# A change to a kernel

A Trainium2 kernel in raw Bass. Each change is traced through the code before it is run; then its result is given, and at the end why.

## The inputs

The reference program's inputs, by name, type and shape:

~~~text
x: float32 [4, 512, 128]
ctx_1024: float32 [4, 77, 128]
mask_Bx1xSx1_fk0: float32 [4, 1, 512, 1]
L0_attn_W_attn: float32 [128, 256]
L0_attn_W_k2: float32 [128, 128]
L0_attn_W_proj: float32 [128, 128]
L0_xattn_gamma_x: float32 [128]
L0_xattn_beta_x: float32 [128]
L0_xattn_gamma_l: float32 [128]
L0_xattn_beta_l: float32 [128]
L0_xattn_Wq: float32 [128, 512]
L0_xattn_Wkv: float32 [128, 1024]
L0_xattn_Wo: float32 [512, 128]
L0_ffn_sim_matrix: float32 [128, 16]
L0_ffn_gates: float32 [16]
L0_ffn_q_proj: float32 [16, 128, 64]
L0_ffn_k_proj: float32 [16, 128, 64]
L0_ffn_v_proj: float32 [16, 128, 64]
L0_ffn_o_proj: float32 [16, 64, 128]
L1_attn_WQ: float32 [128, 128]
L1_attn_WK: float32 [128, 128]
L1_attn_WV: float32 [128, 128]
L1_attn_WO: float32 [128, 128]
L1_xattn_wq_w: float32 [128, 128]
L1_xattn_wq_b: float32 [128]
L1_xattn_wk_w: float32 [128, 128]
L1_xattn_wk_b: float32 [128]
L1_xattn_wv_w: float32 [128, 128]
L1_xattn_wv_b: float32 [128]
L1_xattn_out_w: float32 [128, 128]
L1_xattn_out_b: float32 [128]
L1_ffn_Wg_s: float32 [256, 128]
L1_ffn_Wu_s: float32 [256, 128]
L1_ffn_Wd_s: float32 [128, 256]
L1_ffn_Wg: float32 [8, 256, 128]
L1_ffn_Wu: float32 [8, 256, 128]
L1_ffn_Wd: float32 [8, 128, 256]
L1_ffn_Wr: float32 [8, 128]
L1_ffn_rb: float32 [8]
L2_attn_W_value: float32 [128, 128]
L2_attn_b_value: float32 [128]
L2_attn_W_off: float32 [128, 128]
L2_attn_b_off: float32 [128]
L2_attn_W_attn: float32 [128, 64]
L2_attn_b_attn: float32 [64]
L2_attn_W_out: float32 [128, 128]
L2_attn_b_out: float32 [128]
L2_attn_W_proj: float32 [128, 128]
L2_attn_b_proj: float32 [128]
L2_xattn_wq: float32 [128, 128]
L2_xattn_bq: float32 [128]
L2_xattn_wk: float32 [128, 128]
L2_xattn_bk: float32 [128]
L2_xattn_wv: float32 [128, 128]
L2_xattn_bv: float32 [128]
L2_xattn_wo: float32 [128, 128]
L2_xattn_bo: float32 [128]
L2_ffn_w_q: float32 [2048, 128]
L2_ffn_keys: float32 [8, 32, 2, 128]
L2_ffn_expert_down: float32 [1024, 128]
L2_ffn_expert_up: float32 [1024, 128]
L2_ffn_norm_w: float32 [128]
L3_attn_Wq: float32 [128, 128]
L3_attn_bq: float32 [128]
L3_attn_Wk: float32 [128, 128]
L3_attn_bk: float32 [128]
L3_attn_Wv: float32 [128, 128]
L3_attn_bv: float32 [128]
L3_xattn_Wq: float32 [128, 1024]
L3_xattn_Wk: float32 [128, 1024]
L3_xattn_Wv: float32 [128, 1024]
L3_xattn_Wk_ip: float32 [128, 1024]
L3_xattn_Wv_ip: float32 [128, 1024]
L3_xattn_Wo: float32 [1024, 128]
L3_xattn_bo: float32 [128]
L3_ffn_w_gate: float32 [352, 128]
L3_ffn_w_up: float32 [352, 128]
L3_ffn_w_down: float32 [128, 352]
~~~

## The kernel

This version passes the check below. Parts that the changes do not touch are left out, as marked.

~~~python
from contextlib import ExitStack, contextmanager
from dataclasses import dataclass
from typing import Callable, Optional
import numpy as np
import concourse.bass as bass
from concourse import mybir
F32 = mybir.dt.float32
BF16 = mybir.dt.bfloat16
I32 = mybir.dt.int32
ALU = mybir.AluOpType
ACT = mybir.ActivationFunctionType
AX_X = mybir.AxisListType.X
P = 128
B, T, D = 4, 512, 128
TJ = T // P
# ... lines 16 to 18 left out
STREAMS = 2
# ... lines 20 to 26 left out
HEADS8, HD8 = 16, 8
def host_constants():
    c = {}
    c["ident"] = np.eye(P, dtype=np.float32)
    c["ones_rows"] = np.ones((3, HEADS8 // 2 * T), np.float32).astype(mybir.dt.np(BF16))
    selmax = np.zeros((P, HEADS8 // 2, P), np.float32)
    for p in range(P):
        g = (p % 64 if p % 64 < 24 else p % 32) // 3
        if g < HEADS8 // 2:
            selmax[p, g, :] = 1
    c["selmax"] = selmax.astype(mybir.dt.np(BF16))
    mask = np.zeros((P, T), np.float32)
    mask[:, T - P:] = np.where(np.tril(np.ones((P, P))) > 0, 0.0, -1e30)
    c["causal"] = mask
    c["strict_upper"] = np.triu(np.ones((P, P), np.float32), 1)
    c["headblock"] = np.kron(np.eye(HEADS8, dtype=np.float32), np.ones((HD8, HD8), np.float32))
    c["quadcol"] = np.kron(np.eye(4, dtype=np.float32), np.ones((32, 1), np.float32))
    c["quadhalf"] = 0.5 * c["quadcol"]
    selhead = np.zeros((P, 4, 4, LC), np.float32)
    for q in range(4):
        for g in range(4):
            selhead[32 * q + 3 * g:32 * q + 3 * g + 3, q, g, :] = 1
    c["selhead"] = selhead.astype(mybir.dt.np(BF16))
    c["headcol4"] = np.tile(np.kron(np.eye(4, dtype=np.float32), np.ones((HD8, 1), np.float32)), (4, 1))
    ang = np.arange(T)[None, :] * (10000.0 ** (-2.0 * np.arange(HD8 // 2) / HD8))[:, None]
    c["cos8"] = np.tile(np.repeat(np.cos(ang), 2, axis=0), (HEADS8, 1)).astype(np.float32)
    c["sin8"] = np.tile(np.repeat(np.sin(ang), 2, axis=0), (HEADS8, 1)).astype(np.float32)
    rot = np.zeros((P, P), np.float32)
# ... lines 55 to 58 left out
    ang = np.arange(LC)[None, :] * (1.0 / 10000.0 ** (np.arange(0, 64, 2) / 64.0))[:, None]
    c["cos64"] = np.tile(np.cos(ang), (4, 1)).astype(np.float32)
    c["sin64"] = np.tile(np.sin(ang), (4, 1)).astype(np.float32)
    rot = np.zeros((P, P), np.float32)
# ... lines 63 to 67 left out
    c["rows14"] = np.tile(np.arange(14, dtype=np.float32), (P, 1))
    c["refpos"] = (np.linspace(0.0, 1.0, T).astype(np.float32) - 0.5).reshape(TJ, P).T.copy()
    rep = np.zeros((16, 112), np.float32)
    hm = np.zeros((112, 2, P), np.float32)
# ... lines 72 to 117 left out
    I = 352
# ... lines 119 to 150 left out
    return np.concatenate(columns, axis=1), places
# ... lines 152 to 161 left out
        self.sem, self.base = sem, base
# ... lines 163 to 165 left out
class Program:
    span: float
    tensor: Optional[Callable] = None
    scalar: Optional[Callable] = None
    vector: Optional[Callable] = None
    gpsimd: Optional[Callable] = None
    sync: Optional[Callable] = None
# ... lines 173 to 179 left out
class Stream:
    def __init__(self, nc, index, shared, banks, semaphores):
        self.nc, self.index, self.w = nc, index, shared
        self.bank = banks
        self.semaphores, self.levels, self.next_signal = semaphores, [0] * len(semaphores), 0
        self.n_tiles = 0
    def signals(self, **totals):
        out = []
        for total in totals.values():
            i = self.next_signal % len(self.semaphores)
            self.next_signal += 1
            out.append(Signal(self.semaphores[i], self.levels[i]))
# ... lines 192 to 217 left out
def weave(tracks):
    heads = []
    for i, steps in enumerate(tracks):
        t = next(steps, None)
        if t is not None:
            heads.append((t, i, steps))
    while heads:
# ... lines 225 to 227 left out
        after = next(steps, None)
        if after is not None:
            assert after >= t - 1e-6, (t, after)
            heads.append((after, i, steps))
def fetch_batch(s, t, x, batch, free):
    x_loaded, mask_loaded, moe_loaded = s.load_signals(3)
    s.fetched, s.moe_loaded = (x_loaded(32), mask_loaded(16)), moe_loaded(16)
    def sync(sp):
        yield 0
        if free is not None:
            sp.wait_ge(*free)
        sp.dma_start(x[:], t["x"][batch].rearrange("(j p) d -> p j d", p=P)).then_inc(x_loaded.sem, 16)
        sp.dma_start(s.ctx[0:LC, :], t["ctx_1024"][batch]).then_inc(x_loaded.sem, 16)
        sp.dma_start(s.mask_rows[0:TJ, :], t["mask_Bx1xSx1_fk0"][batch].rearrange("o (j p) e -> (o j) (p e)", p=P)).then_inc(mask_loaded.sem, 16)
        sp.dma_start(s.buffer[:, 0:t["moe"].shape[1]], t["moe"]).then_inc(moe_loaded.sem, 16)
    return Program(0.0, sync=sync)
def turn_batch(s, t, x, batch, free):
    s.new_stage()
    cleared, turned, xT_ready, mask_ready = s.signals(cleared=1, turned=2, xT_ready=1, mask_ready=1)
# ... lines 247 to 249 left out
    s.x_ready, s.xT_ready, s.rest_loaded = x_loaded, xT_ready(1), rest_loaded(32)
    bank = s.bank
    def sync(sp):
        yield 0
        sp.wait_ge(*cleared(1))
        y = t["x"][batch]
        sp.dma_start(s.x_next[:, 0:TJ - 1, :], y[1:T - P + 1, :].rearrange("(j p) d -> p j d", p=P)).then_inc(rest_loaded.sem, 16)
        sp.dma_start(s.x_next[0:P - 1, TJ - 1, :], y[T - P + 1:T, :]).then_inc(rest_loaded.sem, 16)
    def vector(v):
        yield 0
        if free is not None:
            v.wait_ge(*free)
        v.memset(s.x_next[96:P, TJ - 1, :], 0.0).then_inc(cleared.sem, 1)
    def tensor(pe):
# ... lines 264 to 267 left out
        pe.transpose(bank[1][:, 0:LC], s.ctx[0:LC, :], s.w["ident"][0:LC, 0:LC]).then_inc(turned.sem, 1)
        yield 6
        pe.wait_ge(*mask_loaded)
        pe.transpose(bank[2][:, 0:TJ], s.mask_rows[0:TJ, :], s.w["ident"][0:TJ, 0:TJ]).then_inc(turned.sem, 1)
    def scalar(a):
        yield 4
        a.wait_ge(*turned(1))
        a.copy(s.ctxT[:], bank[1][:, 0:LC])
        a.copy(s.xT[:], bank[0][:]).then_inc(xT_ready.sem, 1)
        yield 7
        a.wait_ge(*turned(2))
        a.copy(s.mask[:], bank[2][:, 0:TJ]).then_inc(mask_ready.sem, 1)
    s.mask_ready = mask_ready(1)
    return Program(8.0, tensor=tensor, scalar=scalar, vector=vector, sync=sync)
def add_norm(s, branch, branch_ready, out=None):
    chain, var_ready, eps_added, rstd_ready, x_ready, turned, xT_ready, stored = s.signals(
        chain=1 + TJ, var_ready=TJ, eps_added=1, rstd_ready=1, x_ready=TJ, turned=1 if out is None else 0, xT_ready=1 if out is None else 0, stored=16 if out is not None else 0)
    x = s.x
    res, stats, mv, ve, rstd = s.res, s.stats, s.mv, s.ve, s.rstd
    bank = s.bank
    s.x_ready, s.xT_ready = x_ready(TJ), xT_ready(1)
    def vector(v):
        yield 0
        v.wait_ge(*branch_ready)
        v.tensor_tensor(res[:], x[:], branch, ALU.add).then_inc(chain.sem, 1)
        v.wait_ge(*chain(1))
        for j in range(TJ):
            v.bn_stats(stats[:, j, :], res[:, j, :]).then_inc(chain.sem, 1)
        v.wait_ge(*chain(1 + TJ))
        for j in range(TJ):
            v.bn_aggr(mv[:, j, :], stats[:, j, :]).then_inc(var_ready.sem, 1)
        yield 4
        v.wait_ge(*rstd_ready(1))
        for j in range(TJ):
            v.tensor_scalar(x[:, j, :], res[:, j, :], mv[:, j, 0:1], rstd[:, j:j + 1],
                            ALU.subtract, ALU.mult).then_inc(x_ready.sem, 1)
    def gpsimd(g):
        yield 2
        g.wait_ge(*var_ready(TJ))
        g.tensor_scalar(ve[:], mv[:, :, 1], EPS, None, ALU.add).then_inc(eps_added.sem, 1)
        g.wait_ge(*eps_added(1))
        g.tensor_tensor(rstd[:], ve[:], s.minus_half[:, 0:TJ], ALU.pow).then_inc(rstd_ready.sem, 1)
    def tensor(pe):
        yield 5
        for j in range(TJ):
            pe.wait_ge(*x_ready(j + 1))
            mm = pe.transpose(bank[0][:, j * P:(j + 1) * P], x[:, j, :], s.w["ident"][:])
        mm.then_inc(turned.sem, 1)
    def scalar(a):
        yield 6
        a.wait_ge(*turned(1))
        a.copy(s.xT[:], bank[0][:]).then_inc(xT_ready.sem, 1)
    def store(sp):
        yield 5
        sp.wait_ge(*x_ready(TJ))
        sp.dma_start(out, x[:]).then_inc(stored.sem, 16)
        yield 7
        sp.wait_ge(*stored(16))
    if out is not None:
        return Program(7.0, vector=vector, gpsimd=gpsimd, sync=store)
    return Program(7.0, vector=vector, gpsimd=gpsimd, tensor=tensor, scalar=scalar)
def attention8_plan(KC, T1, D1=0.7, D2=0.65):
    plan = []
    ring = []
    for i in range(HEADS8 // 2):
        ring += [("score", u) for u in range(2 * TJ * i, 2 * TJ * (i + 1))]
        if i == HEADS8 // 4:
            ring.append(("turn", 0))
    follow = {"score": "max", "turn": "rows"}
    for n, (kind, u) in enumerate(ring):
        at = T1 + D1 * n
        plan += [(at, kind, u), (at + 1.0, follow[kind], u)]
        if (kind, u) == ("score", HEADS8 * TJ // 2 - 1):
            plan.append((at + 1.0, "split", 0))
        if kind == "turn":
            plan.append((at + 1.6, "spread", 0))
# ... lines 344 to 347 left out
    for n in range(n_st):
        plan.append((T2 + D2 * n, "st", n))
        plan.append((T2 + D2 * n + 0.6, "exp", n))
        plan.append((T2 + D2 * n + 1.0, "select", n))
    for u in range(n_st // 4):
        at = T2 + D2 * (4 * u + 4) + 1.0
        plan.append((at, "pv", u))
# ... lines 355 to 359 left out
def attention8(s, wq, wk, wv, scale, causal=False, bq=None, bk=None, bv=None, rope=False, wo=None, first_wait=None):
    H, G, KC = HEADS8, HEADS8 // 4, TJ
# ... lines 362 to 364 left out
    x, x_ready, xT_ready = s.x, s.x_ready, s.xT_ready
    (qk_projected, v_projected, qk_biased, rotated, rope_chain, roped, keys_split, queries_split, keys_repeated, queries_repeated, v_ready, ring_ready,
     scores_read, chain, max_split, max_turned, max_copied, first_rows, last_rows, st_ready, exp_done, exp_masked, pv_done, out_copied, out_turned,
     att_ready, att_turned, attT_ready, branch_ready, ones_loaded, *pairs_loaded) = s.signals(
        qk_projected=2, v_projected=1 if wv is not None else 0, qk_biased=2, rotated=2 if rope else 0, rope_chain=4 if rope else 0,
        roped=2 if rope else 0, keys_split=4, queries_split=4, keys_repeated=2, queries_repeated=2, v_ready=1, ring_ready=len(ring) - 1, scores_read=H * TJ,
        chain=12 + G, max_split=2, max_turned=2, max_copied=2, first_rows=16 * 6, last_rows=16 * 6, st_ready=H * KC, exp_done=H * KC,
        exp_masked=H * KC if causal else 0, pv_done=G * KC, out_copied=G, out_turned=G, att_ready=G,
        att_turned=1 if wo is not None else 0, attT_ready=1 if wo is not None else 0, branch_ready=1 if wo is not None else 0,
        ones_loaded=32, **{f"pairs_loaded{n}": 64 * (b - a) for n, (a, b) in enumerate(PAIR_GROUPS)})
    s.new_stage()
    qk = s.tile("qk", [P, 2, T])
    under_PT = s.at
    rest = s.tile("rest", [P, 2, T])
    parts = s.tile("parts", [P, 2, SLOTS, T], BF16)
    s.at = under_PT
    PT = s.tile("PT", [P, 2, 4, T])
    QS = s.tile("QS", [P, H // 2, T], BF16)
    KS = s.tile("KS", [P, H // 2, T], BF16)
    mx = s.tile("mx", [P, TJ, H])
    nm16 = s.tile("nm16", [P, TJ, H], BF16)
    nm = s.tile("nm", [P, 2, TJ, 2, 3, H // 4])
    nmT = s.tile("nmT", [3 * H // 2, 2, T], BF16)
    rden = s.tile("rden", [P, TJ, 4])
    junk = rest
    attT, oT = qk[:, 0, :], qk[:, 1, :]
    bank, vaug = s.bank, s.vaug
    OUT = bank[3]
    scores = [(2 * i + o, j) for i in range(H // 2) for j in range(TJ) for o in range(2)]
    ST = {n: (n // (4 * KC), n // 4 % KC, n % 4) for n in range(4 * KC * G)}
    def q0_of(c):
        return c * P if causal else 0
    def stack(h, more=0):
        return slice(64 * (h % 2), 64 * (h % 2) + SLOTS * HD8 + more)
    counted = {step: n + 1 for n, step in enumerate(step for step in ring if step[0] != "turn")}
    def turn_bank(u):
        return bank[slot[("turn", 0)] % 4] if u == 0 else bank[3]
    def freed(n):
        kind, u = ring[n]
        return max_copied(u + 1) if kind == "turn" else scores_read(u + 1)
    def tensor(pe):
        yield 0
        pe.wait_ge(*xT_ready)
        if first_wait is not None:
# ... lines 409 to 411 left out
        if wv is not None:
            yield 1
            for c in range(KC):
                o = bank[2][:, c * P:(c + 1) * P]
                mm = pe.matmul(o, s.xT[:, c * P:(c + 1) * P], wv, start=True, stop=bv is None)
                if bv is not None:
# ... lines 418 to 424 left out
        yield T1
        pe.wait_ge(*v_ready(1))
        for t, kind, u in plan:
            yield t
            if (kind, u) in slot:
                n = slot[(kind, u)]
                if n >= 4:
                    pe.wait_ge(*freed(n - 4))
            if kind == "score":
                h, j = scores[u]
                for loaded, (first, last) in zip(pairs_loaded, PAIR_GROUPS):
                    if u == 2 * TJ * first:
                        pe.wait_ge(*loaded(64 * (last - first)))
                n_keys = (j + 1) * P if causal else T
                pe.matmul(bank[n % 4][:, 0:n_keys], QS[stack(h), h // 2, j * P:(j + 1) * P], KS[stack(h), h // 2, 0:n_keys],
                          start=True, stop=True, tile_position=(64 * (h % 2), 0)).then_inc(ring_ready.sem, 1)
            elif kind == "turn":
                pe.wait_ge(*max_split(u + 1))
                for j in range(TJ):
                    mm = pe.transpose(turn_bank(u)[0:3 * H // 2, j * P:(j + 1) * P], nm[:, u, j].rearrange("p o w g -> p (o w g)"), s.w["ident"][:])
                mm.then_inc(max_turned.sem, 1)
            elif kind == "st":
                g, c, i = ST[u]
                h = 4 * g + i
                if u == 0:
                    pe.wait_ge(*ones_loaded(32))
                    pe.wait_ge(*first_rows(96))
                    pe.wait_ge(*scores_read(H * TJ))
                if h == H // 2 and c == 0:
                    pe.wait_ge(*last_rows(96))
                if u >= 3:
                    pe.wait_ge(*exp_done(u - 2))
                pe.matmul(bank[u % 3][:, q0_of(c):T], KS[stack(h, 3), h // 2, c * P:(c + 1) * P], QS[stack(h, 3), h // 2, q0_of(c):T],
                          start=True, stop=True, tile_position=(64 * (h % 2), 0)).then_inc(st_ready.sem, 1)
            elif kind == "pv":
                g, c = u // KC, u % KC
                pe.wait_ge(*(exp_masked if causal else exp_done)(4 * u + 4))
# ... lines 462 to 465 left out
                for i in range(4):
                    mm = pe.matmul(OUT[32 * i:32 * i + 9, q0_of(c):T], vaug[:, c, 4 * g + i, :], PT[:, u % 2, i, q0_of(c):T],
                                   start=(c == 0), stop=(c == KC - 1), tile_position=(0, 32 * i), skip_group_check=True)
# ... lines 469 to 474 left out
        if wo is not None:
# ... lines 476 to 485 left out
    def sync(sp):
        yield T1 - 2
        for ready in (keys_split(4), queries_split(4), keys_repeated(2), queries_repeated(2)):
            sp.wait_ge(*ready)
        for loaded, (first, last) in zip(pairs_loaded, PAIR_GROUPS):
            for h in range(2 * first, 2 * last):
                for q, to in ((1, KS), (0, QS)):
                    sp.dma_start(to[stack(h), h // 2, :], parts[h * HD8:(h + 1) * HD8, q, :, :]).then_inc(loaded.sem, 16)
        for o in range(2):
            row = 64 * o + SLOTS * HD8
            sp.dma_start(KS[row:row + 3].rearrange("p i t -> p (i t)"), s.ones_rows).then_inc(ones_loaded.sem, 16)
        for t, kind, u in plan:
            yield t
            if kind == "spread":
                sp.wait_ge(*max_copied(u + 1))
                for o in range(2):
                    for w in range(3):
                        row = 64 * o + SLOTS * HD8 + w
                        at = 12 * o + 4 * w
                        sp.dma_start(QS[row:row + 1, 4 * u:4 * u + 4, :], nmT[at:at + 4, u, :]).then_inc((first_rows, last_rows)[u].sem, 16)
    def scalar(a):
# ... lines 507 to 516 left out
        else:
            a.wait_ge(*x_ready)
# ... lines 519 to 542 left out
        if wo is not None:
# ... lines 544 to 546 left out
    def split_up(eng, q, done):
        whole, left = qk[:, q, :], rest[:, q, :]
# ... lines 549 to 557 left out
    def gpsimd(g_):
# ... lines 559 to 562 left out
        if causal:
# ... lines 564 to 571 left out
    def vector(v):
        if rope:
            link = Chain(v, rope_chain)
            for q in (1, 0):
                yield 7 - 2 * q
                v.wait_ge(*rotated(2 - q))
                link(v.tensor_tensor(rest[:, q, :], bank[q][:], s.w["sin8"][:], ALU.mult))
                link(v.tensor_tensor(qk[:, q, :], qk[:, q, :], s.w["cos8"][:], ALU.mult))
                v.tensor_tensor(qk[:, q, :], qk[:, q, :], rest[:, q, :], ALU.add).then_inc(roped.sem, 1)
        yield T1 - 4
        v.wait_ge(*(roped if rope else qk_biased)(2))
        for _ in split_up(v, 0, queries_split):
            yield T1 - 3
        link = Chain(v, chain)
        for t, kind, u in plan:
            yield t
            if kind == "max":
                h, j = scores[u]
                n = slot[("score", u)]
                v.wait_ge(*ring_ready(counted[("score", u)]))
                if causal:
                    w = (j + 1) * P
                    if u >= 2:
                        v.wait_ge(*scores_read(u - 1))
                    v.tensor_tensor_reduce(junk[:, u % 2, 0:w], bank[n % 4][:, 0:w], s.w["causal"][:, T - w:T], 1.0, -3e38,
                                           ALU.add, ALU.max, mx[:, j, h:h + 1]).then_inc(scores_read.sem, 1)
                else:
                    v.tensor_reduce(mx[:, j, h:h + 1], bank[n % 4][:], AX_X, ALU.max).then_inc(scores_read.sem, 1)
            elif kind == "split":
                by_parity = lambda t_: t_.rearrange("p j (g o) -> p j o g", o=2)
                v.wait_ge(*scores_read(H * TJ // 2 * (u + 1)))
                heads = slice(H // 2 * u, H // 2 * (u + 1))
                m, m16 = mx[:, :, heads], nm16[:, :, heads]
                link(v.tensor_scalar(m, m, -1.0, None, ALU.mult))
                for w in range(3):
                    link(v.tensor_copy(m16, m))
                    ins = v.tensor_copy(nm[:, u, :, :, w, :], by_parity(m16))
                    if w < 2:
                        link(v.tensor_tensor(m, m, m16, ALU.subtract))
                ins.then_inc(max_split.sem, 1)
            elif kind == "att":
                v.wait_ge(*out_turned(u + 1))
# ... lines 614 to 619 left out
    span = end + (4 if wo is not None else 0.5)
    program = Program(span, tensor=tensor, scalar=scalar, vector=vector, gpsimd=gpsimd, sync=sync)
    return program, (branch_ready(1) if wo is not None else att_ready(G))
def project_out(s, attT, n_in, wo, ready, branch_ready, at, bo=None):
    def tensor(pe):
        yield at
        pe.wait_ge(*ready)
        for j in range(TJ):
            o = s.bank[3][:, j * P:(j + 1) * P]
            for i in range(n_in):
                mm = pe.matmul(o, attT[:, i, j * P:(j + 1) * P], wo[:, i, :], start=(i == 0), stop=(i == n_in - 1 and bo is None))
            if bo is not None:
# ... lines 632 to 636 left out
def l0_attn(s):
    scale = HD8 ** -0.5
    xT_ready, rest_loaded = s.xT_ready, s.rest_loaded
    attention, att_ready = attention8(s, s.w["wqk0"][:, 0:D], s.w["wqk0"][:, D:2 * D], None, scale, causal=True)
    G = HEADS8 // 4
# ... lines 642 to 658 left out
    bank = s.bank
# ... lines 660 to 671 left out
    def tensor(pe):
        yield 0
        pe.wait_ge(*xT_ready)
# ... lines 675 to 744 left out
    def gpsimd(g):
        yield 4
        g.wait_ge(*tanh_done(2))
        g.tensor_scalar(ka[:], ka[:], 0.5, 0.5, ALU.mult, ALU.add).then_inc(ka_ready.sem, 1)
        for i in range(G):
            g.tensor_scalar(kaG[:, i, :], kaT[:], s.w["quadhalf"][:, i:i + 1], s.w["quadhalf"][:, i:i + 1], ALU.mult, ALU.add).then_inc(kaT_ready.sem, 1)
    def vector(v):
# ... lines 752 to 764 left out
        for t, kind, u in plan:
# ... lines 766 to 772 left out
            elif kind == "add":
                v.wait_ge(*sums_turned(u + 1))
                heads = s.att[:, :, 4 * u * HD8:(4 * u + 4) * HD8].rearrange("p j (h d) -> p j h d", h=4)
                v.tensor_tensor(heads, heads, SUMS.rearrange("p (j h e) -> p j h e", j=TJ, h=4)[:, :, :, 0:HD8], ALU.add).then_inc(sums_added.sem, 1)
# ... lines 777 to 779 left out
        v.tensor_tensor(s.att[:, 1:TJ, :], s.att[:, 1:TJ, :], bank[3][:, P:T].rearrange("p (j d) -> p j d", d=P), ALU.add).then_inc(error_added.sem, 1)
# ... lines 781 to 783 left out
def attend64(s, H, qT, kT, tail_at, NK, values, chunks, wo, at, ready, bo=None):
    PAIRS, NC = H // 2, len(chunks)
    has_main = tail_at > 0
    S = 2 if has_main else 1
# ... lines 788 to 823 left out
    PT = s.tile("PT", [P, 2, 2, T])
    attT = qT
    bank = s.bank
    def tail_scores(n):
        return bank[n % 4][:, 0:TJ * LC].rearrange("p (j n) -> p j n", j=TJ)
    def tensor(pe):
        for t, kind, u in plan:
            yield t
            if kind == "score":
# ... lines 833 to 835 left out
                if u >= 4 and u % 2 == 0:
                    pe.wait_ge(*scores_read(u - 2))
# ... lines 838 to 851 left out
            elif kind == "st":
# ... lines 853 to 860 left out
                for o in range(2):
                    pe.matmul(bank[o][0:rows, :], s.w["selmax"][64 * o:64 * o + 3 * PAIRS, i, 0:rows], nmT[64 * o:64 * o + 3 * PAIRS, :],
                              start=False, stop=True, tile_position=(64 * o, 0)).then_inc(st_ready.sem, 1)
# ... lines 864 to 875 left out
    def scalar(a):
        for t, kind, u in plan:
            yield t
            if kind == "den":
                form, h, j = ring[u]
                a.wait_ge(*lows_ready(u + 1))
                if u >= 4:
                    a.wait_ge(*scores_read(u - 3))
                junk = PT[:, u // 2 % 2, u % 2, :]
# ... lines 885 to 890 left out
                ins.then_inc(scores_read.sem, 1)
# ... lines 892 to 894 left out
            elif kind == "log":
                a.wait_ge(*(total_ready(1) if has_main else scores_read(len(ring))))
# ... lines 897 to 907 left out
    def vector(v):
# ... lines 909 to 914 left out
        for t, kind, u in plan:
            yield t
            if kind == "max":
                form, h, j = ring[u]
                v.wait_ge(*scores_ready(u + 1))
                if form == "main":
                    v.tensor_reduce(low[:, 1, j, h:h + 1], bank[u % 4][:], AX_X, ALU.min).then_inc(lows_ready.sem, 1)
                else:
                    v.tensor_reduce(low[:, 0, :, h], tail_scores(u), AX_X, ALU.min).then_inc(lows_ready.sem, 1)
# ... lines 924 to 927 left out
            elif kind == "total":
                v.wait_ge(*scores_read(len(ring)))
                v.wait_ge(*factor_ready(1))
                link(v.tensor_tensor(gap[:], gap[:], den[:], ALU.mult))
                v.tensor_tensor(total[:], gap[:, 0], gap[:, 1], ALU.add).then_inc(total_ready.sem, 1)
# ... lines 933 to 945 left out
def l0_xattn(s):
    H = 8
    NK = LC + T
    x_ready, xT_ready = s.x_ready, s.xT_ready
# ... lines 950 to 962 left out
    (stats_ready, var_ready, eps_added, rstd_ready, normed, turned, scaled, projected, copied_a, copied_v, rope_parts) = s.signals(
        stats_ready=6, var_ready=5, eps_added=1, rstd_ready=1, normed=5, turned=2, scaled=2, projected=15, copied_a=8, copied_v=7,
        rope_parts=2)
    bank = s.bank
# ... lines 967 to 985 left out
    def tensor(pe):
        yield 6
        pe.wait_ge(*xT_ready)
        for i, (t_, n) in enumerate(toks):
# ... lines 990 to 992 left out
            if i >= 3:
                mm.then_inc(turned.sem, 1)
# ... lines 995 to 1017 left out
    def scalar(a):
        yield 7
        a.wait_ge(*turned(1))
        a.activation(lnT[:], bank[0][:], ACT.Identity, bias=s.w["bl"][:, 0:1], scale=s.w["gl"][:, 0:1]).then_inc(scaled.sem, 1)
        a.wait_ge(*turned(2))
# ... lines 1023 to 1027 left out
    def gpsimd(g):
        yield 3
        g.wait_ge(*var_ready(5))
        g.tensor_scalar(ve[:], mv[:, :, 1], EPS, None, ALU.add).then_inc(eps_added.sem, 1)
        g.wait_ge(*eps_added(1))
        g.tensor_tensor(rstd[:], ve[:], s.minus_half[:, 0:5], ALU.pow).then_inc(rstd_ready.sem, 1)
    def vector(v):
        yield 0
        v.wait_ge(*x_ready)
# ... lines 1037 to 1041 left out
        for i, (t_, n) in enumerate(toks):
            v.bn_aggr(mv[0:n, i, :], stats[0:n, i, :]).then_inc(var_ready.sem, 1)
        yield 5
        v.wait_ge(*rstd_ready(1))
# ... lines 1046 to 1048 left out
        for u in range(1, len(units), 2):
            yield T1 + D1 * u + 1.0
            v.wait_ge(*projected(u + 1))
            if units[u][0] == "rotate":
# ... lines 1053 to 1056 left out
                v.tensor_tensor(kT[:, :, T:NK], kT[:, :, T:NK], rotk[:], ALU.add).then_inc(copied_v.sem, 1)
# ... lines 1058 to 1064 left out
def l3_xattn(s):
    H = 16
    xT_ready, x_ready, loaded = s.xT_ready, s.x_ready, s.cross3_loaded
# ... lines 1068 to 1073 left out
    bank = s.bank
# ... lines 1075 to 1089 left out
    def tensor(pe):
        yield 0
        pe.wait_ge(*loaded)
        pe.wait_ge(*xT_ready)
# ... lines 1094 to 1119 left out
def attention8_context(s, wq, wk, wv, scale, bq, bk, bv, wo, bo, query_mask=None):
    H, G, nk = HEADS8, HEADS8 // 4, LC
    x_ready, xT_ready, mask_ready = s.x_ready, s.xT_ready, s.mask_ready
# ... lines 1123 to 1138 left out
    (projected, q_ready, keys_ready, v_ready, scores_ready, scores_read, chain, max_split, max_turned, max_copied, st_ready, exp_done, pv_done,
     out_copied, out_turned, att_ready, att_turned, attT_ready, branch_ready) = s.signals(
        projected=3, q_ready=1 + 4, keys_ready=1, v_ready=1, scores_ready=len(units), scores_read=len(units),
        chain=7 + G * (2 if query_mask is not None else 1), max_split=1, max_turned=1, max_copied=1, st_ready=H, exp_done=H, pv_done=G,
# ... lines 1143 to 1147 left out
    mx = s.tile("mx8", [P, TJ, H])
# ... lines 1149 to 1151 left out
    PT = s.tile("PT8", [P, 2, 4, T])
# ... lines 1153 to 1155 left out
    bank = s.bank
# ... lines 1157 to 1162 left out
    def tensor(pe):
        yield 0
        pe.wait_ge(*xT_ready)
# ... lines 1166 to 1173 left out
        for t, kind, u in plan:
            yield t
            if kind == "score":
                j, q = units[u]
                if u >= 4:
                    pe.wait_ge(*scores_read(u // 2 * 2 - 2))
                pe.matmul(score_bank(u), qG[half(q // 2), q, j * P:(j + 1) * P], keys[half(q // 2)].rearrange("p h n -> p (h n)"),
                          start=True, stop=True, tile_position=(64 * (q // 2), 0)).then_inc(scores_ready.sem, 1)
# ... lines 1182 to 1186 left out
            elif kind == "st":
# ... lines 1188 to 1191 left out
                for o in range(2):
                    pe.matmul(bank[o][0:nk, :], keys[half(o), u // 2, :], qG[half(o), u % 2 + 2 * o, :], start=True, stop=False,
                              tile_position=(64 * o, 0))
                for o in range(2):
                    pe.matmul(bank[o][0:nk, :], s.w["selhead"][half(o), u % 2 + 2 * o, u // 2, :], nmT[half(o), :], start=False, stop=True,
                              tile_position=(64 * o, 0)).then_inc(st_ready.sem, 1)
# ... lines 1198 to 1244 left out
    def vector(v):
# ... lines 1246 to 1248 left out
        v.wait_ge(*x_ready)
# ... lines 1250 to 1252 left out
        v.scalar_tensor_tensor(keys[:], bank[1][:, 0:nk].unsqueeze(1).to_broadcast([P, 4, nk]), bk,
                               s.w["headcol4"][:].unsqueeze(2).to_broadcast([P, 4, nk]), ALU.add, ALU.mult).then_inc(keys_ready.sem, 1)
# ... lines 1255 to 1259 left out
        for t, kind, u in plan:
            yield t
            if kind == "max":
                j, q = units[u]
                v.wait_ge(*scores_ready(u + 1))
                v.tensor_reduce(mx[:, j, 4 * q:4 * q + 4], score_bank(u).rearrange("p (h n) -> p h n", h=4), AX_X, ALU.max).then_inc(scores_read.sem, 1)
            elif kind == "split":
                v.wait_ge(*scores_read(len(units)))
# ... lines 1268 to 1286 left out
def l1_attn(s):
    program, ready = attention8(s, s.w["wq1"][:], s.w["wk1"][:], s.w["wv1"][:], HD8 ** -0.5, causal=True, wo=s.w["wo1"][:],
                                first_wait=s.late_loaded)
    return [program], branch_psum(s), ready
def l3_attn(s):
    program, ready = attention8(s, s.w["wq3"][:], s.w["wk3"][:], s.w["wv3"][:], HD8 ** -0.5, bq=s.w["bq3"][:, 0:1], bk=s.w["bk3"][:, 0:1],
# ... lines 1293 to 1300 left out
def l0_ffn(s):
    E = 16
    x, x_ready, xT_ready, loaded = s.x, s.x_ready, s.xT_ready, s.moe_loaded
    w = s.moe
    bank = s.bank
# ... lines 1306 to 1326 left out
    PT = s.tile("PT6", [P, TJ, P])
    mx = s.tile("mx6", [P, TJ])
    rd = s.tile("rd6", [P, TJ])
    units = [(j, g) for j in range(TJ) for g in range(E // 2)]
    U = len(units)
    chain, logits_ready, norm_ready, inv_ready, gated_ready, exp_ready, projected, mixed, mixed_all, turned, qk_ready, v_ready = s.signals(
        chain=2 + 2 + TJ + 2 + 2 + 2 + 1 + 4, logits_ready=1, norm_ready=1, inv_ready=1, gated_ready=1, exp_ready=1, projected=U, mixed=2 * U,
# ... lines 1334 to 1336 left out
    def mix_tensor(pe):
        yield 0
        pe.wait_ge(*xT_ready)
# ... lines 1340 to 1354 left out
        mm.then_inc(turned.sem, 1)
# ... lines 1356 to 1359 left out
    def mix_scalar(a):
# ... lines 1361 to 1364 left out
        a.wait_ge(*turned(1))
        a.copy(qT[:], bank[0][0:64, :])
        a.copy(kT[:], bank[1][0:64, :]).then_inc(qk_ready.sem, 1)
    def mix_vector(v):
# ... lines 1369 to 1372 left out
        v.wait_ge(*x_ready)
# ... lines 1374 to 1401 left out
        for n, (j, g) in enumerate(units):
            yield T1 + D1 * n
            v.wait_ge(*projected(n + 1))
            for i in range(2):
# ... lines 1406 to 1409 left out
                else:
                    v.wait_ge(*mixed(2 * n + i - 1))
                    v.scalar_tensor_tensor(mix[:, i, j, :], src, rw[:, j, e:e + 1], mix[:, i, j, :],
                                           ALU.mult, ALU.add).then_inc(mixed.sem, 1)
        yield end1 - 4
        v.wait_ge(*mixed(2 * U))
        v.tensor_tensor(mix[:, 0], mix[:, 0], mix[:, 1], ALU.add).then_inc(mixed_all.sem, 1)
# ... lines 1417 to 1456 left out
    def attend_scalar(a):
        for t, kind, u in steps:
            yield t
            n = (u + 1) * P
            if kind == "exp":
# ... lines 1462 to 1464 left out
                a.activation(prob[:, u % 2, 0:n], masked[:, u % 2, 0:n], ACT.Exp, bias=mx[:, u:u + 1], scale=scale).then_inc(exp_done.sem, 1)
# ... lines 1466 to 1470 left out
    def attend_vector(v):
        for t, kind, u in steps:
            yield t
            n = (u + 1) * P
            if kind == "max":
# ... lines 1476 to 1478 left out
                v.tensor_tensor(masked[:, u % 2, 0:n], bank[u % 2][:, 0:n], s.w["causal"][:, T - n:T], ALU.add).then_inc(shifted.sem, 1)
                v.wait_ge(*shifted(u + 1))
                v.tensor_reduce(mx[:, u:u + 1], masked[:, u % 2, 0:n], AX_X, ALU.max).then_inc(raw_max.sem, 1)
                v.wait_ge(*raw_max(u + 1))
                v.tensor_scalar(mx[:, u:u + 1], mx[:, u:u + 1], -scale, None, ALU.mult).then_inc(max_ready.sem, 1)
# ... lines 1484 to 1558 left out
def l1_ffn(s):
    E = EXPERTS
    xT_ready = s.xT_ready
    expert_loaded = s.expert_loaded
    bank = s.bank
    units = [(e, i) for e in range(E) for i in range(2)]
    logits_ready, tanh_ready, logits_read, chain, up_ready, act_ready, gate_read, hidden_ready, down_ready, added = s.signals(
# ... lines 1566 to 1581 left out
    def tensor(pe):
        yield 0
        pe.wait_ge(*xT_ready)
# ... lines 1585 to 1631 left out
    def vector(v):
# ... lines 1633 to 1642 left out
        def add(e):
            v.wait_ge(*down_ready(e + 1))
            for j in range(TJ):
# ... lines 1646 to 1648 left out
                else:
                    v.wait_ge(*added(TJ * (e - 1) + j + 1))
                    v.scalar_tensor_tensor(s.att[:, j, :], src, cw[:, j, e - 1:e], s.att[:, j, :], ALU.mult, ALU.add).then_inc(added.sem, 1)
        for n, (e, i) in enumerate(units):
            yield max(2, D1 * n + 2.2)
            v.wait_ge(*act_ready(n + 1))
            v.scalar_tensor_tensor(sg[:, n % 2, :], act[:, n % 2, :], 1.0, bank[2 * n % 3], ALU.add, ALU.mult).then_inc(gate_read.sem, 1)
# ... lines 1656 to 1675 left out
    return Program(0.0, sync=sync)
# ... lines 1677 to 1684 left out
    return Program(0.0, sync=sync)
# ... lines 1686 to 1693 left out
    return Program(0.0, sync=sync)
def l2_attn(s):
    R, HP = 14, 64
    xT_ready = s.xT_ready
# ... lines 1698 to 1706 left out
    mx = s.tile("mx7", [P, TJ * 16])
# ... lines 1708 to 1716 left out
    bank = s.bank
# ... lines 1718 to 1723 left out
    def tensor(pe):
        yield 0
        pe.wait_ge(*xT_ready)
# ... lines 1727 to 1799 left out
    def vector(v):
# ... lines 1801 to 1803 left out
        v.tensor_scalar(iy[:], off[:, :, :, 1], -0.5, None, ALU.add).then_inc(iy_ready.sem, 1)
# ... lines 1805 to 1808 left out
        v.tensor_tensor(heads4(lg[:]), bank[1][:, 0:TJ * HP].rearrange("p (m q) -> p m q", q=4), over4(mx[:]), ALU.subtract).then_inc(shifted.sem, 1)
# ... lines 1810 to 1819 left out
        for j in range(TJ):
# ... lines 1821 to 1825 left out
            v.tensor_reduce(rows[:, j, :].rearrange("p (h r) -> p h r", r=R), hat[:, j % 2].rearrange("p (h q) r -> p h r q", q=4),
                            AX_X, ALU.add).then_inc(rows_ready.sem, 1)
# ... lines 1828 to 1831 left out
def l2_ffn(s):
    NH, NK, EC = 8, 32, 8
    KEPT = 2
    x, x_ready, xT_ready, loaded = s.x, s.x_ready, s.xT_ready, s.product_loaded
    w = s.product
    bank = s.bank
    N = TJ * NH
    (chain, limits_ready, squares_ready, eps_added, inv_ready, xs_ready, xs_turned, xnT_ready, hidden_ready, gelu_ready, sim_ready, sim_copied, summed,
     risen, marked, added, weighted, out_ready) = s.signals(
        chain=1 + 4 * TJ, limits_ready=TJ, squares_ready=1, eps_added=1, inv_ready=1, xs_ready=TJ, xs_turned=1, xnT_ready=1, hidden_ready=EC, gelu_ready=EC,
# ... lines 1842 to 1864 left out
    def tensor(pe):
        yield 6
        pe.wait_ge(*xT_ready)
# ... lines 1868 to 1912 left out
    def gpsimd(g):
        yield 3
        g.wait_ge(*squares_ready(1))
        g.tensor_scalar(n2[:], n2[:], 1.0 / D, 1e-6, ALU.mult, ALU.add).then_inc(eps_added.sem, 1)
        g.wait_ge(*eps_added(1))
        g.tensor_tensor(inv[:], n2[:], s.minus_half[:, 0:TJ], ALU.pow).then_inc(inv_ready.sem, 1)
        for j in range(TJ):
            for h in range(NH):
# ... lines 1921 to 1928 left out
                g.tensor_tensor(fs[:, n % 2], m[:, 0, :].unsqueeze(2).to_broadcast([P, NK, NK]),
                                m[:, 1, :].unsqueeze(1).to_broadcast([P, NK, NK]), ALU.add).then_inc(summed.sem, 1)
    def scalar(a):
# ... lines 1932 to 1948 left out
        for j in range(TJ):
            for h in range(NH):
                n = j * NH + h
                yield at(j, h) + 0.4
                total, ready = sum_of(n)
                a.wait_ge(*ready)
# ... lines 1955 to 1962 left out
    def vector(v):
        link = Chain(v, chain)
        yield 0
        v.wait_ge(*x_ready)
        link(v.tensor_tensor(sq[:], x[:], x[:], ALU.mult))
        v.tensor_reduce(n2[:], sq[:], AX_X, ALU.add).then_inc(squares_ready.sem, 1)
# ... lines 1969 to 1988 left out
        def floored(j, h):
            n = j * NH + h
            total, ready = sum_of(n)
            v.wait_ge(*ready)
# ... lines 1993 to 2022 left out
    link(v.tensor_reduce(block_max, blocks(src), AX_X, ALU.max, apply_absolute_value=True))
# ... lines 2024 to 2036 left out
QUANTISE_LINKS = 10
# ... lines 2038 to 2040 left out
def l3_ffn(s):
    I = 352
    IC = [(0, P), (P, P), (2 * P, I - 2 * P)]
    NW = 2 * I
    x, x_ready, xT_ready = s.x, s.x_ready, s.xT_ready
    bank = s.bank
    chain, xq_turned, xqT_ready, up_ready, tanh_ready, gate_read, h_read, hq_turned, hqT_ready, branch_ready = s.signals(
        chain=4 * QUANTISE_LINKS, xq_turned=2, xqT_ready=2, up_ready=TJ, tanh_ready=TJ, gate_read=TJ, h_read=TJ, hq_turned=2, hqT_ready=6,
# ... lines 2049 to 2066 left out
    def tensor(pe):
        for q in range(2):
            yield TURN[q]
            pe.wait_ge(*xT_ready)
            pe.wait_ge(*chain(QUANTISE_LINKS * (q + 1)))
# ... lines 2072 to 2082 left out
        for q in range(2):
            yield TH[q] + 7.0
            pe.wait_ge(*chain(QUANTISE_LINKS * (q + 3)))
# ... lines 2086 to 2113 left out
    def vector(v):
# ... lines 2115 to 2120 left out
        def gated(j):
            v.wait_ge(*tanh_ready(j + 1))
            v.scalar_tensor_tensor(h[:, j, :], th[:], 1.0, bank[1][:, 0:I], ALU.add, ALU.mult).then_inc(gate_read.sem, 1)
# ... lines 2124 to 2126 left out
        v.wait_ge(*x_ready)
# ... lines 2128 to 2139 left out
STAGES = [l0_attn, l0_xattn, l0_ffn, l1_attn, l1_xattn, l1_ffn, l2_attn, l2_xattn, l2_ffn, l3_attn, l3_xattn, l3_ffn]
# ... lines 2141 to 2143 left out
def program(nc, t, places):
    k = Shared()
    with ExitStack() as ctx:
# ... lines 2147 to 2151 left out
        k.bank = [psum[:, i, :] for i in range(8)]
# ... lines 2153 to 2164 left out
        for name, arr in t["constants"].items():
# ... lines 2166 to 2168 left out
            loads.append((k.w[name][:], arr))
# ... lines 2170 to 2175 left out
        for i in range(STREAMS):
            sems = [ctx.enter_context(nc.semaphore(f"signal{i}_{n}")) for n in range(SIGNALS)]
# ... lines 2178 to 2190 left out
            s.mask = sb("mask", [P, TJ])
# ... lines 2192 to 2200 left out
            streams.append(s)
# ... lines 2202 to 2206 left out
        for s in streams:
            s.late_loaded = (late_loaded, 16 * LATE_LOADS)
            s.next_load = 0
            s.programs = []
            free = None
            for turn in range(B // STREAMS):
                batch = turn * STREAMS + s.index
                slots = [sum(1 for e in range(EXPERTS) if e % EXPERT_SLOTS == i) for i in range(EXPERT_SLOTS)]
                s.expert_loaded = [Signal(sem, 16 * turn * n) for sem, n in zip(s.expert_sems, slots)]
                if turn == 0:
                    s.programs.append(fetch_batch(s, t, s.x_tiles[turn % 2], batch, None))
                s.programs.append(turn_batch(s, t, s.x_tiles[turn % 2], batch, free))
                for i, stage in enumerate(STAGES):
                    last = i == len(STAGES) - 1
                    if stage is l1_attn:
                        s.programs.append(load_experts(s))
                    elif stage is l2_attn:
                        s.programs.append(load_product(s, t["product"]))
                    elif stage is l3_attn:
                        s.programs.append(load_cross3(s, t["cross3"]))
                    elif last and turn + 1 < B // STREAMS:
                        s.programs.append(fetch_batch(s, t, s.x_tiles[(turn + 1) % 2], batch + STREAMS, s.x_ready))
                    programs, branch, ready = stage(s)
                    s.programs += programs
                    s.programs.append(add_norm(s, branch, ready, out=t["out"][batch].rearrange("(j p) d -> p j d", p=P) if last else None))
                free = s.x_ready
        with nc.allow_non_contiguous_dma("rows of a batch"):
            with nc.Block() as block:
                @block.tensor
                def _(pe):
                    weave([track(s.programs, lambda p: p.tensor, pe, LAG * s.index) for s in streams])
                @block.scalar
                def _(a):
                    weave([track(s.programs, lambda p: p.scalar, a, LAG * s.index) for s in streams])
                @block.vector
                def _(v):
                    weave([track(s.programs, lambda p: p.vector, v, LAG * s.index) for s in streams])
                @block.gpsimd
                def _(g):
                    weave([track(s.programs, lambda p: p.gpsimd, g, LAG * s.index) for s in streams])
                @block.sync
                def _(sp):
                    weave([track(s.programs, lambda p: p.sync, sp, LAG * s.index) for s in streams])
# ... lines 2250 to 2252 left out
def setup(nc, k, t, loads, places, late_loads, late_loaded, streams, sems):
    I = 352
# ... lines 2255 to 2267 left out
    raw_loaded, loaded, ready, squared, summed, floored, inverted, sig, weff_ready, chain, quantised, turned, copied = sems
    turns = []
    for g in range(2):
        for i in range(3):
            n = min(P, I - i * P)
            turns.append((k.wgu4T[:, g, i * P:i * P + n], w4[0:n, (3 * g + i) * D:(3 * g + i + 1) * D]))
    for i in range(3):
        n = min(P, I - i * P)
        turns.append((k.wd4T[0:n, i, :], w4[:, 6 * D + i * P:6 * D + i * P + n]))
    with nc.Block() as block:
# ... lines 2278 to 2283 left out
        def _(pe):
# ... lines 2285 to 2292 left out
            pe.wait_ge(ready, 2)
# ... lines 2294 to 2296 left out
            for n, (dst, src) in enumerate(turns):
# ... lines 2298 to 2300 left out
                pe.transpose(k.bank[n % 4][0:cols, 0:rows], src, k.w["ident"][0:rows, 0:rows]).then_inc(turned, 1)
        @block.scalar
        def _(a):
# ... lines 2304 to 2310 left out
            for n, (dst, src) in enumerate(turns):
                a.wait_ge(turned, n + 1)
# ... lines 2313 to 2315 left out
        def _(v):
            count = [0]
            def link(ins):
                ins.then_inc(chain, 1)
                count[0] += 1
                v.wait_ge(chain, count[0])
# ... lines 2322 to 2324 left out
            v.memset(k.minus_half[:], -0.5).then_inc(ready, 1)
            v.memset(squares[:], 1.0).then_inc(ready, 1)
# ... lines 2327 to 2331 left out
            v.wait_ge(ready, 2)
# ... lines 2333 to 2352 left out
        return nc.dram_tensor(name, a.shape, mybir.dt.from_np(a.dtype), kind="ExternalInput").ap()
# ... lines 2354 to 2365 left out
~~~

## The check

Each version is built for the chip and then run in the instruction-level simulator with its race detector on. The run must end, and the outputs must be finite and agree with the reference within bounds. A version can fail by a data race, a semaphore race, a deadlock, NaN or inf, wrong values, a read of memory that it has not written, or a refusal by the build. The simulator fills memory that was never written with NaN and refuses most reads of bytes that still belong to an earlier tile.

## Change 1, to the kernel above

~~~diff
--- before.py
+++ after.py
@@ -281,7 +281,7 @@
     return Program(8.0, tensor=tensor, scalar=scalar, vector=vector, sync=sync)
 def add_norm(s, branch, branch_ready, out=None):
     chain, var_ready, eps_added, rstd_ready, x_ready, turned, xT_ready, stored = s.signals(
-        chain=1 + TJ, var_ready=TJ, eps_added=1, rstd_ready=1, x_ready=TJ, turned=1 if out is None else 0, xT_ready=1 if out is None else 0, stored=16 if out is not None else 0)
+        chain=1 + TJ, var_ready=TJ, eps_added=1, rstd_ready=1, x_ready=TJ, turned=1, xT_ready=1, stored=16 if out is not None else 0)
     x = s.x
     res, stats, mv, ve, rstd = s.res, s.stats, s.mv, s.ve, s.rstd
     bank = s.bank
@@ -324,7 +324,7 @@
         yield 7
         sp.wait_ge(*stored(16))
     if out is not None:
-        return Program(7.0, vector=vector, gpsimd=gpsimd, sync=store)
+        return Program(7.0, vector=vector, gpsimd=gpsimd, sync=store, tensor=tensor, scalar=scalar)
     return Program(7.0, vector=vector, gpsimd=gpsimd, tensor=tensor, scalar=scalar)
 def attention8_plan(KC, T1, D1=0.7, D2=0.65):
     plan = []
@@ -2228,7 +2228,7 @@
                         s.programs.append(fetch_batch(s, t, s.x_tiles[(turn + 1) % 2], batch + STREAMS, s.x_ready))
                     programs, branch, ready = stage(s)
                     s.programs += programs
-                    s.programs.append(add_norm(s, branch, ready, out=t["out"][batch].rearrange("(j p) d -> p j d", p=P) if last else None))
+                    s.programs.append(add_norm(s, branch, ready, out=t["out"][batch].rearrange("(j p) d -> p j d", p=P) if i == 5 else None))
                 free = s.x_ready
         with nc.allow_non_contiguous_dma("rows of a batch"):
             with nc.Block() as block:
~~~

### Trace

1. The diff, in order.
 - `add_norm` signals: `turned=1` and `xT_ready=1` always; `stored` stays 16 when `out` is given.
 - Return for `out is not None`: `tensor` and `scalar` are added. They touch `bank[0]`, `s.xT`, `x` and `ident`.
 - Main loop: `out` is passed when `i == 5`, not when `last`. This moves the store of `x` from the norm after `l3_ffn` (index 11) to the norm after `l1_ffn` (index 5), in both turns of each stream.

2. Signal totals. In the norm at i=5, `mm.then_inc(turned.sem, 1)` fires once, scalar waits `turned(1)` and `a.copy(s.xT[:], bank[0][:])` increments `xT_ready` once. Both totals are 1. `stored` gets one DMA increment of 16, against `stored=16`. At i=11, `out` is None: `stored=0`, `turned=1`, `xT_ready=1`, again matching. The counts close.

3. Does l2_attn still get its xT? Its tensor does `pe.wait_ge(*xT_ready)` with `xT_ready = s.xT_ready`. With the second hunk, the tensor and scalar programs run at i=5, so that wait is met by the copy. No deadlock arises here.

4. What does `t["out"]` receive? Stages 0 to 5 give `x` after layer 1. The only printed `dma_start(out, x[:])` is in `store`, returned only at i=5. Stages 6 to 11 keep updating `x`, and the norm at i=11 has no store. For batch = turn * 2 + index, all four batches would hold the result of half the network: finite, written and far from the reference. This fault is certain if the run reaches the comparison.

5. Is the store ordered with later writes of `x`? At i=5:
 - vector writes `x[:, j, :]` for j=0..3, `x_ready` reaches 4;
 - sync waits `x_ready(TJ)`, then `sp.dma_start(out, x[:]).then_inc(stored.sem, 16)`, then `sp.wait_ge(*stored(16))`.
 The read before the store is ordered. The next writer is vector in the norm at i=6: `v.tensor_scalar(x[:, j, :], res[:, j, :], ...)`, into the same `s.x`. Its waits are `branch_ready`, `chain(1)`, `chain(1 + TJ)` and, through gpsimd, `rstd_ready(1)`. None is `stored`.

6. Could another engine carry the completion across? Only sync waits on `stored(16)`. `load_product` comes next on that queue, but its signal `product_loaded` is taken by `l2_ffn` (i=8), two norms after the write. The printed part of `l2_attn` starts from `xT_ready`, which comes from tensor and scalar, and neither waits for the DMA. Lines 1727 to 1799 are left out; whether they hold a dependence on sync cannot be told, but no printed one exists. The `yield` times only fix issue order within a queue. The Trainium skill's DMA page says that the full completion increment is what shows the transfer to be done, so vector has no such evidence before overwriting `x`.

7. Why was the store sound before? At turn 0 the old store read `x_tiles[0]` after stage 11, and turn 1 uses `x_tiles[1]`. With `B // STREAMS` = 2 there was no third turn to rewrite tile 0. At i=5 the same tile is rewritten by the very next norm, in each turn. The protection came from the alternating tile, and it no longer applies.

8. The other new access: the i=11 norm at turn 0 now transposes into `bank[0]` and scalar reads it. Next, `turn_batch` of turn 1 transposes four blocks into `bank[0]`. Scalar's read is released by `turned(1)`, but its completion signal `xT_ready` has no printed waiter before those transposes. Lines 264 to 267 are left out, so their waits cannot be checked. The fetch of turn 1 is freed by the `x_ready` of the norm after l3_xattn, hence `x_loaded` would not order that scalar read. This is a second possible hazard in the same class, a PSUM write against a read.

9. Weighing. Operands and shapes are as in the other norms, so a build refusal is unlikely. The wrong output of step 4 is certain but only seen at the end of the run. The unordered pair of step 5, DMA read of `x` against vector write of `x`, arises in the middle of the run, and the race detector would meet it first. The forecast is a data race, with wrong values the remaining outcome if the unseen part of `l2_attn` orders the store or the detector lets the distance pass.

Verdict before the run: it fails with a data race (chance of passing: 2 in 100).

### Result

The version failed with a data race.

~~~text
RaceCondition: Single-core race (core 0)
WRITE(x_27) without proper synchronization with prior op READ(x_27) that updates signal1_25 to 102, but this WRITE only waited on signal1_25 >= 86. The prior op is SDMA packets on HWDGE queue of SP (qSPDynamicHW) engines 0,1,2,3,4,5,6,7,8,9,10,11,12,13,14,15 (#221 on engine 0).
Prior Instruction I-31052 :  SP DMACopy wait:S[signal1_22]>=125 out=[dt.float32@out_x_set+65536:[[128, 128], [16384, 4], [1, 128]]] in=[dt.float32@x_27_set:[[512, 128], [128, 4], [1, 128]]] queue=qSPDynamicHW mode=Copy oob_is_err=True cce_op=AluOpType.bypass single_packet=False ant_dge_precooked=True  update:S[signal1_25]+=16
Current Instruction I-23153 : DVE TensorScalarPtr wait:S[signal1_11]>=169 out=[dt.float32@x_27_set:[[512, 128], [1, 128]]] in=[dt.float32@res_30_set:[[512, 128], [1, 128]], dt.float32@mv_37_set:[[8, 128], [1, 1]], dt.float32@rstd_39_set:[[4, 128], [1, 1]]] op0=AluOpType.subtract reverse0=False op1=AluOpType.mult reverse1=False apply_transpose=False is_tensor_scalar_addr=False is_scalar_tensor_tensor=False is_tensor_tensor_scan=False negate_second_output=False  update:S[signal1_12]++1
~~~

## Why change 1 failed

Another version passed the same check. Against the failing version (the hunks that bear on the fault; 6 others are left out):

~~~diff
--- before.py
+++ after.py
@@ -2228,7 +2226,7 @@
                         s.programs.append(fetch_batch(s, t, s.x_tiles[(turn + 1) % 2], batch + STREAMS, s.x_ready))
                     programs, branch, ready = stage(s)
                     s.programs += programs
-                    s.programs.append(add_norm(s, branch, ready, out=t["out"][batch].rearrange("(j p) d -> p j d", p=P) if i == 5 else None))
+                    s.programs.append(add_norm(s, branch, ready, out=t["out"][batch].rearrange("(j p) d -> p j d", p=P) if last else None))
                 free = s.x_ready
         with nc.allow_non_contiguous_dma("rows of a batch"):
             with nc.Block() as block:
~~~

The store of `x` moved from `if last else None` to `if i == 5 else None`, so it runs while six stages are still to come on the same tile. `sp.dma_start(out, x[:]).then_inc(stored.sem, 16)` reads `x_27`; only `sp.wait_ge(*stored(16))` on the sync queue follows it. The next norm's vector code then writes `v.tensor_scalar(x[:, j, :], res[:, j, :], ...)` after `rstd_ready(1)`, never after `stored`.

The message fits. I-31052 raises signal1_25 to 102; the writer I-23153 is known only to follow 86, and 102 - 86 = 16, the one store. The offset 65536 = 512 * 128 is batch 1, so stream 1, turn 0. That I-23153 belongs to the norm after `l2_attn` is likely; the message names no stage.

The deciding rule comes from the Trainium skill's DMA page: only the full completion increment shows a DMA finished. The repair restores `if last else None`. This cures the fault: no later norm rewrites that tile, since turn 1 uses `x_tiles[1]`. The six other hunks are not printed; the printed one alone takes the store out of the norm at i=5 and so removes this pair.

On a chip nothing orders the pair either, so a late DMA could send overwritten rows; a whole stage lies between, and how often it would happen is not run. The output would be wrong regardless, being the result of layer 1.

The trace in hindsight. Step 5 decided it: the writer's waits contain no `stored`, and step 6 found no printed path carrying the completion across. The result settles step 6's doubt about the left-out `l2_attn` lines: they do not order the write.

Step 6 is false in "two norms after the write": between the write in norm 6 and `l2_ffn` (i=8) stands one norm, i=7.

Step 8 rested on left-out lines, including "transposes four blocks into `bank[0]`". That hazard stays unsettled: the run stopped at the other race, and whether the passing version's last norm still returns tensor and scalar programs is in hunks that are not printed. Step 4's wrong output is certain from the code but was never reached; the passing version stores at the last norm and does not have it.

To carry over. When a DMA store of a reused SBUF tile moves to an earlier point in a kernel, find the next writer of that tile and check that it is ordered after the store, for example by its own engine's waits leading back to the store's full completion increment. A wait on the issuing queue alone does not hold back the vector engine.
